# A change to a kernel

A Trainium2 kernel in raw Bass. Each change is traced through the code before it is run; then its result is given, and at the end why.

## The inputs

From the reference program:

~~~python
kernel_name = 'mk_flamingo_gated_d1_seqx_r2_c77b94'
~~~

The reference program's inputs, by name, type and shape:

~~~text
x: float32 [2, 2048, 512]
ctx_1024: float32 [2, 77, 512]
g_xattn: float32 [1]
g_ffn: float32 [1]
L0_xattn_Wq: float32 [512, 512]
L0_xattn_Wk: float32 [512, 512]
L0_xattn_Wv: float32 [512, 512]
L0_xattn_Wo: float32 [512, 512]
L0_ffn_w_gate: int32 [1536, 512]
L0_ffn_w_up: int32 [1536, 512]
L0_ffn_w_down: int32 [512, 1536]
~~~

## The kernel

This version passes the check below. Parts that the changes do not touch are left out, as marked.

~~~python
import concourse.bass as bass
from concourse import mybir
from contextlib import ExitStack
def flamingo_gated_block(
    nc: bass.Bass,
    x: bass.AP,
    x_t: bass.AP,
    ctx_t: bass.AP,
    g_xattn: bass.AP,
    g_ffn: bass.AP,
    wq_t: bass.AP,
    wk_t: bass.AP,
    wv_t: bass.AP,
    wo_t: bass.AP,
    w_gate_t: bass.AP,
    w_up_t: bass.AP,
    w_down_t: bass.AP,
    rs_row: bass.AP,
    x_mid: bass.AP,
    out: bass.AP,
):
    f32, f32r, i32 = mybir.dt.float32, mybir.dt.float32r, mybir.dt.int32
    ALU = mybir.AluOpType
    ACT = mybir.ActivationFunctionType
    AX = mybir.AxisListType
    P = 128
    B, SQ, D = x.shape
    SK = ctx_t.shape[1] // B
    HID = w_gate_t.shape[1]
    H, HD = 16, 32
    SCALE = HD ** -0.5
    NEG = -1e9
    EPS = 1e-5
    W_SCALE = 1.0 / 127.0
    KD = D // P
    TT = 4
    TB = TT * P
    NB = B * SQ // TB
    BPB = SQ // TB
    HG = P // HD
    G = H // HG
    GK = HG * SK
    UH = H // 2
    HK = UH * SK
    SH = 2 * (GK - 2 * P)
    CS = [0, P, 2 * P, 2 * P + SH, 3 * P + SH]
    CU = len(CS)
    NC = 2 * CU
    NV = 3 * G
    MH = HID // P
    EXACT = 2.0 ** 12
    NT = B * SQ // P
# ... lines 53 to 59 left out
    def t_base(n):
        return 4 + 12 * n
    V_AT = 4
    M_Q1 = V_AT + B
    def m_base(n):
        return M_Q1 + 4 + 12 * (n - 1) - (4 if isinstance(n, int) and n == NB else 0)
    def h_base(n):
        return 8 + 8 * (n - 1)
    T_P2 = t_base(NB)
    M_LAST = m_base(NB)
    M_P2 = M_LAST + 8
    H_LAST = h_base(NB - 1) + 4
    ctx = ExitStack()
    with ctx:
        def sb(name, shape, dt=f32, where=ctx):
            return where.enter_context(nc.sbuf_tensor(name, shape, dt))
        def sem(name):
            return ctx.enter_context(nc.semaphore(name))
# ... lines 78 to 95 left out
        wide_f = sb("wide_f", [1, 1])
        wide = sb("wide", [1, 1], i32)
        raw = sb("raw", [P, 3, KD, P * 2], i32)
        with ExitStack() as a1:
            wq = sb("wq", [P, 2, KD, D], f32r, a1)
            xT = sb("xT", [P, 2, KD, TB], f32r, a1)
            x_ln = sb("x_ln", [P, TT, D], f32, a1)
            wv_stage = sb("wv_stage", [P, KD, D], f32, a1)
        with ExitStack() as a2:
            wide_gu = sb("wide_gu", [P, KD, 2, HID], f32, a2)
        w_gu = sb("w_gu", [P, KD, 2 * HID], f32r)
        with ExitStack() as b1:
            qT = sb("qT", [P, 2, G, TB], f32r, b1)
            K = sb("K", [P, 2, B, G, GK], f32r, b1)
            e = sb("e", [P, 2, H, SK], f32, b1)
        with ExitStack() as b2:
            x2 = sb("x2", [P, 2, TT, D], f32, b2)
            xh = sb("xh", [P, TT, D], f32, b2)
            xT2 = sb("xT2", [P, 2, KD, TB], f32r, b2)
        with ExitStack() as b3:
            wide_x = sb("wide_x", [P, D], f32, b3)
            wide_xh = sb("wide_xh", [P, D], f32, b3)
            wide_xT = sb("wide_xT", [P, KD, P], f32, b3)
            wide_th = sb("wide_th", [P, 2, P], f32, b3)
            wide_h = sb("wide_h", [P, MH, P], f32, b3)
        sb("region_b", [P, 2 * G * TB + 2 * B * G * GK + 2 * H * SK])
        with ExitStack() as c0:
            wq_stage = sb("wq_stage", [P, KD, D], f32, c0)
            wk_stage = sb("wk_stage", [P, KD, D], f32, c0)
            ctx_stage = sb("ctx_stage", [P, KD, B * SK], f32, c0)
            avg = sb("avg", [P, P], f32, c0)
        with ExitStack() as c1:
            pT = sb("pT", [P, 2, NC, TB], f32r, c1)
            xs = sb("xs", [P, KD, TB], f32, c1)
        with ExitStack() as c2:
            wide_raw = sb("wide_raw", [P, KD * 2 * HID], i32, c2)
        hT = sb("hT", [P, 2, MH, TB], f32r)
        with ExitStack() as d1:
            V = sb("V", [P, 2, B, NV, P], f32r, d1)
        with ExitStack() as d2:
            wide_d = sb("wide_d", [P, MH, D], f32, d2)
        w_d = sb("w_d", [P, MH, D], f32r)
        with ExitStack() as e0:
            v_keys = sb("v_keys", [P, B, D], f32, e0)
            v_full = sb("v_full", [P, B, NV, P], f32, e0)
        with ExitStack() as e2:
            th = sb("th", [P, 2, TB], f32, e2)
            hid = sb("hid", [P, 2, TB], f32, e2)
        aT = sb("aT", [P, 2, G, TB], f32r)
        wo = sb("wo", [P, 2, KD, D], f32r)
        x_res = sb("x_res", [P, TT, D])
        psum = ctx.enter_context(nc.psum_tensor("psum", [P, 8, 512], f32))
        s_bank = [psum[:, 0:2, :], psum[:, 2:4, :]]
        t_bank = [psum[:, 4, :], psum[:, 5, :]]
        m_bank = [psum[:, 6, :], psum[:, 7, :]]
        consts_ready = sem("consts_ready")
        const_step = sem("const_step")
        half_ready = sem("half_ready")
        gates_in = sem("gates_in")
        gates_tanh = sem("gates_tanh")
        gate_ready = sem("gate_ready")
        wk_in, wv_in, wo_in = sem("wk_in"), sem("wv_in"), sem("wo_in")
        wq_in = [sem(f"wq_in{k}") for k in range(KD)]
        ctx_in = sem("ctx_in")
        w_hi = sem("w_hi")
        w_split, wo_split = sem("w_split"), sem("wo_split")
        k_zero, v_zero = sem("k_zero"), sem("v_zero")
        k_full, k_hi, k_split = sem("k_full"), sem("k_hi"), sem("k_split")
        v_in = [sem(f"v_in{b}") for b in range(B)]
        v_hi, v_split = sem("v_hi"), sem("v_split")
        x_in = [sem(f"x_in{t}") for t in range(TT)]
        xs_in = [sem(f"xs_in{k}") for k in range(KD)]
        rs_out, rsb_in = sem("rs_out"), sem("rsb_in")
        x_scaled, x_hi, x_lo = sem("x_scaled"), sem("x_hi"), sem("x_lo")
        avg_ready, wq_mean, wq_centred = sem("avg_ready"), sem("wq_mean"), sem("wq_centred")
        bn_done = sem("bn_done")
        stats_ready = sem("stats_ready")
        var_eps = sem("var_eps")
        rstd_ready = sem("rstd_ready")
        x_normed = sem("x_normed")
        dve_passed, pool_passed, sp_passed = sem("dve_passed"), sem("pool_passed"), sem("sp_passed")
        t_full, t_hi, t_free = sem("t_full"), sem("t_hi"), sem("t_free")
        m_full, m_hi, m_free = sem("m_full"), sem("m_hi"), sem("m_free")
        s0_full, s1_full = sem("s0_full"), sem("s1_full")
        mx0_done, mx1_done = sem("mx0_done"), sem("mx1_done")
        s0_shifted = sem("s0_shifted")
        nmx_ready = sem("nmx_ready")
        exp0_done, exp1_done = sem("exp0_done"), sem("exp1_done")
        sum_done = sem("sum_done")
        rden0_ready, rden1_ready = sem("rden0_ready"), sem("rden1_ready")
        p0_ready, p1_ready = sem("p0_ready"), sem("p1_ready")
        res_in = [sem(f"res_in{t}") for t in range(TT)]
        mid_out = [sem(f"mid_out{t}") for t in range(TT)]
        raw_in = [sem(f"raw_in{i}") for i in range(3)]
        raw_used = [sem(f"raw_used{i}") for i in range(3)]
        x2_in = [sem(f"x2_in{i}") for i in range(2)]
        bn2_done, stats2_ready = sem("bn2_done"), sem("stats2_ready")
        var2_eps, rstd2_ready = sem("var2_eps"), sem("rstd2_ready")
        x2_normed = sem("x2_normed")
        gu_full, tanh_done, gu_free = sem("gu_full"), sem("tanh_done"), sem("gu_free")
        silu_done = sem("silu_done")
        h_hi, h_lo = sem("h_hi"), sem("h_lo")
        w_max_done, w_top_done = sem("w_max_done"), sem("w_top_done")
        w_top_row = sem("w_top_row")
        top_done, wide_cmp = sem("top_done"), sem("wide_cmp")
        wide_ready = sem("wide_ready")
        wide_raw_in, wide_converted = sem("wide_raw_in"), sem("wide_converted")
        wide_x_in, wide_out = sem("wide_x_in"), sem("wide_out")
        wide_bn, wide_stats, wide_eps, wide_rstd = (sem(n) for n in ("wide_bn", "wide_stats", "wide_eps", "wide_rstd"))
        wide_normed, wide_t, wide_xt_ready = sem("wide_normed"), sem("wide_t"), sem("wide_xt_ready")
        wide_gu_full, wide_tanh, wide_silu = sem("wide_gu_full"), sem("wide_tanh"), sem("wide_silu")
        wide_hid, wide_down, wide_result = sem("wide_hid"), sem("wide_down"), sem("wide_result")
        out_done = [sem(f"out_done{i}") for i in range(2)]
        def raw_parts():
            gate = w_gate_t.rearrange("(k p) h -> p k h", p=P)
            up = w_up_t.rearrange("(k p) h -> p k h", p=P)
            down = w_down_t.rearrange("(k p) d -> p k d", p=P)
            parts = []
            for m in range(MH):
                c = slice(m * P, (m + 1) * P)
                parts.append(([(gate[:, :, c], slice(0, P)), (up[:, :, c], slice(P, 2 * P))],
                              w_gu[:, :, 2 * P * m:2 * P * (m + 1)]))
            for m in range(0, MH, 2):
                parts.append(([(down[:, m:m + 2, :], None)], w_d[:, m:m + 2, :]))
            return parts
        PARTS = raw_parts()
        def v_places():
            places = []
            for odd in range(2):
                for c in range(3):
                    start = CS[2 * odd + c]
                    for j in range(HG):
                        first = (odd * HG + j) * SK
                        lo = max(first, start)
                        hi = min(first + SK, start + (SH if 2 * odd + c == 2 else P))
                        if lo < hi:
                            places.append((odd, c, j, lo - start, lo - first, hi - lo))
            return places
        V_PLACES = v_places()
        P_PARTS = ((0, 4), (4, 4), (8, 2))
        def too_wide(eng):
            eng.wait_ge(wide_ready, 1)
            return eng.value_load(wide[0:1, 0:1], min_val=0, max_val=1) == 1
        def raw_copy(i):
            srcs, dst = PARTS[i]
            src = raw[:, i % 3]
            if len(srcs) == 1:
                src = src.rearrange("p k c -> p (k c)").rearrange("p (m d) -> p m d", d=D)
            return dst, src
        def raw_arrived(i):
            return 16 * sum(len(PARTS[j][0]) for j in range(i % 3, i + 1, 3))
# ... lines 247 to 249 left out
            def load_x(n, first=False):
                if not first:
                    sp.wait_ge(bn_done, 4 * n)
                    sp.sem_inc(sp_passed, 1)
                for t in range(TT):
                    rows = x_f[n, :, t, :] if isinstance(n, int) and n == 0 else x_rows[n, :, t, :]
                    sp.dma_start(x_ln[:, t, :], rows).then_inc(x_in[t], 16)
            def load_xs(n, first=False):
                for k in range(KD):
                    if not first:
                        sp.wait_ge(x_lo, 4 * (n - 2) + k + 1)
                        sp.sem_inc(sp_passed, 1)
                    sp.dma_start(xs[:, k, :], xt_f[n, :, k, :]).then_inc(xs_in[k], 16)
            def spread_rstd(n, first=False):
                sp.wait_ge(rstd_ready, n + 1)
                sp.sem_inc(sp_passed, 1)
                sp.dma_start(rs_row[n].rearrange("(p t) -> p t", t=TT), rstd[:, :]).then_inc(rs_out, 16)
                sp.wait_ge(rs_out, 16 * n)
                sp.sem_inc(sp_passed, 1)
                if not first:
                    sp.wait_ge(x_scaled, 4 * (n - 1))
                sp.sem_inc(sp_passed, 1)
                sp.dma_start(rsb[:, :], rs_row[n].unsqueeze(0).to_broadcast([P, TB])).then_inc(rsb_in, 16)
            def load_mid(n, slot):
                sp.dma_start(x2[:, slot], mid_f[n]).then_inc(x2_in[slot], 16)
# ... lines 275 to 322 left out
            def fetch(i):
                if i >= 3:
                    sp.wait_ge(raw_used[i % 3], i // 3)
                srcs, _ = PARTS[i]
                for src, cols in srcs:
                    if cols is None:
                        dst = raw[:, i % 3].rearrange("p k c -> p (k c)").rearrange("p (m d) -> p m d", d=D)
                    else:
                        dst = raw[:, i % 3, :, cols]
                    sp.dma_start(dst, src).then_inc(raw_in[i % 3], 16)
# ... lines 333 to 341 left out
            def store(n, slot):
                for t in range(TT):
                    sp.wait_ge(m_free, M_P2 + 4 * n + t + 1)
                    sp.dma_start(out_f[n, :, t, :], x2[:, slot, t, :]).then_inc(out_done[slot], 16)
# ... lines 346 to 369 left out
        def _(pool):
            steps = [0]
            def step(ins):
                steps[0] += 1
                ins.then_inc(const_step, 1)
                pool.wait_ge(const_step, steps[0])
            def select(t, pattern, base, channel, fill, op):
                step(nc.gpsimd.affine_select(out=t, in_=t, compare_op=op, fill=fill, base=base,
                                             pattern=pattern, channel_multiplier=channel))
            nc.gpsimd.memset(half[:, :], -0.5).then_inc(half_ready, 1)
            nc.gpsimd.memset(avg[:, :], 1.0 / D).then_inc(avg_ready, 1)
            step(nc.gpsimd.memset(ident[:, :], 0.0))
            select(ident[:, :], [[-1, P]], 0, 1, 1.0, ALU.not_equal)
            nc.gpsimd.memset(K[:, :, :, :, :].bitcast(f32), 0.0).then_inc(k_zero, 1)
            def rstd1(n):
                pool.wait_ge(stats_ready, 4 * n + 4)
                pool.sem_inc(pool_passed, 1)
                if not (isinstance(n, int) and n <= 1):
                    pool.wait_ge(rs_out, 16 * (n - 1))
                    pool.sem_inc(pool_passed, 1)
                nc.gpsimd.tensor_scalar(rstd[:, :], mv[:, :, 1], 1.0, EPS, ALU.mult, ALU.add).then_inc(var_eps, 1)
                pool.wait_ge(var_eps, n + 2)
                nc.gpsimd.tensor_tensor(rstd[:, :], rstd[:, :], half[:, :], ALU.pow).then_inc(rstd_ready, 1)
            def normalise0():
                nc.gpsimd.tensor_scalar(nmean[:, :], mv[:, :, 0], -1.0, 0.0, ALU.mult, ALU.add).then_inc(var_eps, 1)
                rstd1(0)
                pool.wait_ge(rstd_ready, 1)
                pool.sem_inc(pool_passed, 1)
                for t in range(TT):
                    nc.gpsimd.tensor_scalar(x_ln[:, t, :], x_ln[:, t, :], nmean[:, t:t + 1], rstd[:, t:t + 1],
                                            ALU.add, ALU.mult).then_inc(x_normed, 1)
            def x_scale(n):
                pool.wait_ge(rsb_in, 16 * n)
                for k in range(KD):
                    pool.wait_ge(xs_in[k], 16 * n)
                    nc.gpsimd.tensor_tensor(xs[:, k, :], xs[:, k, :], rsb[:, :], ALU.mult).then_inc(x_scaled, 1)
            def x_low_t(n, ks):
                for k in ks:
                    pool.wait_ge(x_hi, 4 * (n - 1) + k + 1)
                    nc.gpsimd.tensor_tensor(xT[:, 1, k, :], xs[:, k, :], xT[:, 0, k, :].bitcast(f32),
                                            ALU.subtract).then_inc(x_lo, 1)
            def probabilities(n, t):
                for u, (rden_ready, p_ready) in enumerate(((rden0_ready, p0_ready), (rden1_ready, p1_ready))):
                    hs = slice(u * UH, (u + 1) * UH)
                    pool.wait_ge(rden_ready, 4 * n + t + 1)
                    nc.gpsimd.tensor_tensor(e[:, t % 2, hs], e[:, t % 2, hs],
                                            rden[:, t % 2, hs].unsqueeze(2).to_broadcast([P, UH, SK]),
                                            ALU.mult).then_inc(p_ready, 1)
            pool.wait_ge(half_ready, 1)
            pool.wait_ge(stats_ready, 4)
            normalise0()
            step(nc.gpsimd.memset(causal[:, :, :], 0.0))
            nc.gpsimd.affine_select(out=causal[:, :, :], in_=causal[:, :, :], compare_op=ALU.is_ge, fill=NEG, base=0,
                                    pattern=[[0, HG], [-1, SK]], channel_multiplier=1).then_inc(consts_ready, 1)
            nc.gpsimd.memset(v_full[:, :, :, :], 0.0).then_inc(v_zero, 1)
            for j in range(2):
                pool.wait_ge(w_hi, KD + j + 1)
                ks = slice(2 * j, 2 * j + 2)
                nc.gpsimd.tensor_tensor(wo[:, 1, ks], x_res[:, ks, :], wo[:, 0, ks].bitcast(f32),
                                        ALU.subtract).then_inc(wo_split, 1)
            rstd1(1)
            probabilities(0, 0)
            x_scale(1)
            probabilities(0, 1)
            x_low_t(1, (0, 1))
            probabilities(0, 2)
            x_low_t(1, (2, 3))
            probabilities(0, 3)
            for b in range(1, B):
                pool.wait_ge(v_hi, b + 1)
                nc.gpsimd.tensor_tensor(V[:, 1, b], v_full[:, b], V[:, 0, b].bitcast(f32),
                                        ALU.subtract).then_inc(v_split, 1)
            def block(n):
                probabilities(n, 0)
                x_scale(n + 1)
                x_low_t(n + 1, (0, 1))
                probabilities(n, 1)
                x_low_t(n + 1, (2, 3))
                probabilities(n, 2)
                probabilities(n, 3)
            rstd1(2)
            with pool.Fori(1, NB - 2) as n:
                block(n)
                rstd1(n + 2)
            block(NB - 2)
            def rstd2(n):
                pool.wait_ge(stats2_ready, 4 * n + 4)
                pool.sem_inc(pool_passed, 1)
                nc.gpsimd.tensor_scalar(rstd[:, :], mv[:, :, 1], 1.0, EPS, ALU.mult, ALU.add).then_inc(var2_eps, 1)
                pool.wait_ge(var2_eps, n + 1)
                nc.gpsimd.tensor_tensor(rstd[:, :], rstd[:, :], half[:, :], ALU.pow).then_inc(rstd2_ready, 1)
            def convert(i):
                pool.wait_ge(raw_in[i % 3], raw_arrived(i))
                nc.gpsimd.tensor_copy(*raw_copy(i)).then_inc(raw_used[i % 3], 1)
            pool.wait_ge(m_full, m_base(NB - 1))
            for t in range(TT):
                probabilities(NB - 1, t)
                if t < 2:
                    convert(2 * t)
            convert(6)
            rstd2(0)
            for i in (8, 10):
                convert(i)
            pool.wait_ge(m_full, M_LAST + 4)
            def h_low(n, m):
                pool.wait_ge(h_hi, MH * n + m + 1)
                nc.gpsimd.tensor_tensor(hT[:, 1, m, :], hid[:, m % 2, :], hT[:, 0, m, :].bitcast(f32),
                                        ALU.subtract).then_inc(h_lo, 1)
            for m in range(MH):
                h_low(0, m)
                if m == 6:
                    rstd2(1)
            with pool.Fori(1, NB - 1) as n:
                for m in range(MH):
                    h_low(n, m)
                    if m == 6:
                        rstd2(n + 1)
            for m in range(MH):
                h_low(NB - 1, m)
            with pool.If(too_wide(pool)):
                with pool.Fori(0, NT) as n:
                    pool.wait_ge(wide_stats, n + 1)
                    pool.sem_inc(pool_passed, 1)
                    nc.gpsimd.tensor_scalar(rstd[:, 0:1], mv[:, 0, 1:2], 1.0, EPS, ALU.mult, ALU.add)\
                        .then_inc(wide_eps, 1)
                    pool.wait_ge(wide_eps, n + 1)
                    nc.gpsimd.tensor_tensor(rstd[:, 0:1], rstd[:, 0:1], half[:, 0:1], ALU.pow).then_inc(wide_rstd, 1)
        @block.scalar
        def _(act):
            act.dma_start(gates[:, 0:1], g_xattn).then_inc(gates_in, 16)
            act.dma_start(gates[:, 1:2], g_ffn).then_inc(gates_in, 16)
            act.wait_ge(gates_in, 32)
            nc.scalar.activation(gate_t[:, :], gates[:, :], ACT.Tanh).then_inc(gates_tanh, 1)
            def split_hi(arrived, dst, src, count=16):
                act.wait_ge(arrived, count)
                nc.scalar.activation(dst, src, ACT.Copy).then_inc(w_hi, 1)
            def k_high(m):
                act.wait_ge(k_full, m + 1)
                for j in range(HG):
                    rows = slice(j * HD, (j + 1) * HD)
                    last = nc.scalar.activation(K[rows, 0, :, m, j * SK:(j + 1) * SK],
                                                psum[rows, m, 0:B * SK].rearrange("p (b s) -> p b s", b=B),
                                                ACT.Copy)
                last.then_inc(k_hi, 1)
            def v_high(b):
                act.wait_ge(v_in[b], 16 * len(V_PLACES))
                nc.scalar.activation(V[:, 0, b], v_full[:, b], ACT.Copy).then_inc(v_hi, 1)
            def wo_high(j):
                split_hi(wo_in, wo[:, 0, 2 * j:2 * j + 2], x_res[:, 2 * j:2 * j + 2, :])
            def t_high(i, slot, dst, parts=4):
                act.wait_ge(t_full, i + 1)
                src = t_bank[slot % 2][:, 0:parts * P].rearrange("p (c n) -> p c n", c=parts)
                nc.scalar.activation(dst, src, ACT.Copy).then_inc(t_hi, 1)
            def x_high(i, t, dst=None):
                t_high(i, t, (xT if dst is None else dst)[:, 0, :, t * P:(t + 1) * P])
            def x_high_t(n, k):
                act.wait_ge(x_scaled, 4 * (n - 1) + k + 1)
                nc.scalar.activation(xT[:, 0, k, :], xs[:, k, :], ACT.Copy).then_inc(x_hi, 1)
            def p_high(n, t, r, at):
                first, parts = P_PARTS[r]
                t_high(t_base(n) + at, at, pT[:, 0, first:first + parts, t * P:(t + 1) * P], parts)
            def m_high(i, slot, dst):
                act.wait_ge(m_full, i + 1)
                nc.scalar.activation(dst, m_bank[slot % 2][:, :], ACT.Copy).then_inc(m_hi, 1)
            def exp0(n, t):
                act.wait_ge(s0_shifted, 4 * n + t + 1)
                nc.scalar.activation(e[:, t % 2, 0:UH, :], e[:, t % 2, 0:UH, :], ACT.Exp, scale=SCALE)\
                    .then_inc(exp0_done, 1)
            def exp1(n, t, between=None):
                act.wait_ge(nmx_ready, 4 * n + t + 1)
                for h in range(UH):
                    last = nc.scalar.activation(
                        e[:, t % 2, UH + h, :], s_bank[1][:, h // HG, (h % HG) * SK:(h % HG + 1) * SK], ACT.Exp,
                        bias=nmx[:, t % 2, h:h + 1], scale=SCALE, accum_out=den[:, t % 2, UH + h:UH + h + 1])
                    if h == UH // 2 - 1 and between is not None:
                        between()
                last.then_inc(exp1_done, 1)
# ... lines 547 to 553 left out
            split_hi(wq_centred, wq[:, 0, 3], wq_stage[:, 3, :], 4)
            act.wait_ge(k_zero, 1)
            for m in range(G):
                if m < 2:
                    k_high(2 * m)
                    k_high(2 * m + 1)
                else:
                    wo_high(m - 2)
                m_high(m, m, qT[:, 0, m, :])
            def convert(i):
                act.wait_ge(raw_in[i % 3], raw_arrived(i))
                nc.scalar.activation(*raw_copy(i), ACT.Copy).then_inc(raw_used[i % 3], 1)
            def step(n, first, query):
                def p(t, r):
                    p_high(n, t, r, 3 * t + r)
                    if r == 2 and not query:
                        if t == 0:
                            act.wait_ge(m_full, m_base(NB - 1))
                        convert((1, 3, 4, 5)[t])
                exp0(n, 0)
                if first:
                    exp1(n, 0)
                else:
                    def weighted(m):
                        m_high(m_base(n) + m, m, aT[:, 0, m, :])
                    weighted(0)
                    exp1(n, 0, lambda: weighted(1))
                    weighted(2)
                    weighted(3)
                    if query:
                        for k in range(KD):
                            x_high_t(n + 1, k)
                q_at = M_Q1 if first else m_base(n) + 8
                def q(m):
                    if query:
                        m_high(q_at + m, m, qT[:, 0, m, :])
                for t in (1, 2):
                    p(t - 1, 0)
                    exp0(n, t)
                    p(t - 1, 1)
                    exp1(n, t)
                    p(t - 1, 2)
                    if first:
                        x_high_t(1, 2 * t - 2)
                        x_high_t(1, 2 * t - 1)
                if first:
                    v_high(0)
                    exp0(n, 3)
                    q(0)
                    p(2, 0)
                    v_high(1)
                    p(2, 1)
                    exp1(n, 3)
                    q(1)
                    p(2, 2)
                    q(2)
                    p(3, 0)
                    p(3, 1)
                    q(3)
                    p(3, 2)
                else:
                    p(2, 0)
                    exp0(n, 3)
                    p(2, 1)
                    exp1(n, 3, lambda: q(0))
                    p(2, 2)
                    q(1)
                    q(2)
                    p(3, 0)
                    q(3)
                    p(3, 1)
                    p(3, 2)
            step(0, True, True)
            with act.Fori(1, NB - 1) as n:
                step(n, False, True)
            step(NB - 1, False, False)
            for m in range(G):
                m_high(M_LAST + m, m, aT[:, 0, m, :])
                if m == 1:
                    convert(7)
            x_high(T_P2, 0, xT2)
            x_high(T_P2 + 1, 1, xT2)
            convert(9)
            x_high(T_P2 + 2, 2, xT2)
            convert(11)
            x_high(T_P2 + 3, 3, xT2)
            act.wait_ge(m_full, M_LAST + 4)
            def tanh_gate(n, m):
                act.wait_ge(gu_full, MH * n + m + 1)
                nc.scalar.activation(th[:, m % 2, :], psum[:, 2 * (m % 2), :], ACT.Tanh, scale=0.5 * W_SCALE)\
                    .then_inc(tanh_done, 1)
            def h_high(n, m):
                act.wait_ge(gu_free, MH * n + m + 1)
                nc.scalar.activation(hT[:, 0, m, :], hid[:, m % 2, :], ACT.Copy).then_inc(h_hi, 1)
            def ffn(n, more, first=False):
                tanh_gate(n, 0)
                for m in range(MH):
                    if m + 1 < MH:
                        tanh_gate(n, m + 1)
                    h_high(n, m)
                    if first and MH + m < len(PARTS):
                        convert(MH + m)
                if more:
                    for t in range(TT):
                        x_high(T_P2 + 4 * n + 4 + t, t, xT2)
            ffn(0, True, True)
            with act.Fori(1, NB - 1) as n:
                ffn(n, True)
            ffn(NB - 1, False)
            with act.If(too_wide(act)):
                with act.Fori(0, NT) as n:
                    for m in range(MH):
                        act.wait_ge(wide_gu_full, MH * n + m + 1)
                        nc.scalar.activation(wide_th[:, m % 2, :], psum[:, 2 * (m % 2), 0:P], ACT.Tanh,
                                             scale=0.5 * W_SCALE).then_inc(wide_tanh, 1)
        @block.vector
        def _(dve):
            def stats(n, t):
                if t == 0 and not (isinstance(n, int) and n == 0):
                    dve.wait_ge(rstd_ready, n)
                dve.wait_ge(x_in[t], 16 * n + 16)
                nc.vector.bn_stats(bn[:, t, :], x_ln[:, t, :]).then_inc(bn_done, 1)
                dve.wait_ge(bn_done, 4 * n + t + 1)
                dve.sem_inc(dve_passed, 1)
                nc.vector.bn_aggr(mv[:, t, :], bn[:, t, :]).then_inc(stats_ready, 1)
            def split_lo(i, dst, src, hi):
                dve.wait_ge(w_hi, i)
                nc.vector.tensor_tensor(dst, src, hi.bitcast(f32), ALU.subtract).then_inc(w_split, 1)
            def t_low(i, slot, dst, hi, parts=4):
                dve.wait_ge(t_hi, i + 1)
                src = t_bank[slot % 2][:, 0:parts * P].rearrange("p (c n) -> p c n", c=parts)
                nc.vector.tensor_tensor(dst, src, hi.bitcast(f32), ALU.subtract).then_inc(t_free, 1)
            def x_low(i, t, of=None):
                of = xT if of is None else of
                c = slice(t * P, (t + 1) * P)
                t_low(i, t, of[:, 1, :, c], of[:, 0, :, c])
            def p_low(n, t, r, at):
                c = slice(t * P, (t + 1) * P)
                first, parts = P_PARTS[r]
                rr = slice(first, first + parts)
                t_low(t_base(n) + at, at, pT[:, 1, rr, c], pT[:, 0, rr, c], parts)
            def m_low(hi_count, slot, dst, hi):
                dve.wait_ge(m_hi, hi_count)
                nc.vector.tensor_tensor(dst, m_bank[slot % 2][:, :], hi.bitcast(f32), ALU.subtract)\
                    .then_inc(m_free, 1)
            def v_low(n, m):
                m_low(h_base(n) + m + 1, m, aT[:, 1, m, :], aT[:, 0, m, :])
            def q_low(hi_count, m):
                m_low(hi_count, m, qT[:, 1, m, :], qT[:, 0, m, :])
            def unit(u):
                return s_bank[u][:, :, 0:GK].rearrange("p g (h k) -> p g h k", h=HG)
            def shift(n, t):
                dve.wait_ge(s0_full, 4 * n + t + 1)
                nc.vector.reduce_max(mx[:, t % 2, 0:UH], unit(0), AX.X).then_inc(mx0_done, 1)
                dve.wait_ge(mx0_done, 4 * n + t + 1)
                for g in range(2):
                    last = nc.vector.tensor_tensor(
                        e[:, t % 2, g * HG:(g + 1) * HG, :], unit(0)[:, g],
                        mx[:, t % 2, g * HG:(g + 1) * HG].unsqueeze(2).to_broadcast([P, HG, SK]), ALU.subtract)
                last.then_inc(s0_shifted, 1)
                dve.wait_ge(s1_full, 4 * n + t + 1)
                nc.vector.reduce_max(mx[:, t % 2, UH:H], unit(1), AX.X).then_inc(mx1_done, 1)
                dve.wait_ge(mx1_done, 4 * n + t + 1)
                nc.vector.tensor_scalar(nmx[:, t % 2, :], mx[:, t % 2, UH:H], -SCALE, None, ALU.mult)\
                    .then_inc(nmx_ready, 1)
            def slot_free(n, t):
                if t >= 2:
                    dve.wait_ge(t_full, t_base(n) + 3 * (t - 1))
                else:
                    dve.wait_ge(t_full, t_base(n) - 3 + 3 * t)
            def denominator0(n, t):
                dve.wait_ge(exp0_done, 4 * n + t + 1)
                nc.vector.reduce_sum(den[:, t % 2, 0:UH], e[:, t % 2, 0:UH, :], AX.X).then_inc(sum_done, 1)
                dve.wait_ge(sum_done, 4 * n + t + 1)
                nc.vector.reciprocal(rden[:, t % 2, 0:UH], den[:, t % 2, 0:UH]).then_inc(rden0_ready, 1)
            def denominator1(n, t):
                dve.wait_ge(exp1_done, 4 * n + t + 1)
                nc.vector.reciprocal(rden[:, t % 2, UH:H], den[:, t % 2, UH:H]).then_inc(rden1_ready, 1)
            def residual(n, t):
                dve.wait_ge(m_full, m_base(n) + 5 + t)
                dve.wait_ge(res_in[t], 16 * n)
                nc.vector.scalar_tensor_tensor(x_res[:, t, :], m_bank[t % 2][:, :], gate_t[:, 0:1], x_res[:, t, :],
                                               ALU.mult, ALU.add).then_inc(m_free, 1)
            for t in range(TT):
                stats(0, t)
            def k_low(m):
                dve.wait_ge(k_hi, m + 1)
                for j in range(HG):
                    rows = slice(j * HD, (j + 1) * HD)
                    c = slice(j * SK, (j + 1) * SK)
                    last = nc.vector.tensor_tensor(K[rows, 1, :, m, c],
                                                   psum[rows, m, 0:B * SK].rearrange("p (b s) -> p b s", b=B),
                                                   K[rows, 0, :, m, c].bitcast(f32), ALU.subtract)
                last.then_inc(k_split, 1)
            def v_low_rows(b):
                dve.wait_ge(v_hi, b + 1)
                nc.vector.tensor_tensor(V[:, 1, b], v_full[:, b], V[:, 0, b].bitcast(f32), ALU.subtract)\
                    .then_inc(v_split, 1)
            def wq_low(k):
                split_lo(k + 1, wq[:, 1, k], wq_stage[:, k, :], wq[:, 0, k])
            dve.wait_ge(wq_mean, 1)
            for k in range(KD):
                dve.wait_ge(wq_in[k], 16)
                nc.vector.tensor_tensor(wq_stage[:, k, :], wq_stage[:, k, :], m_bank[1][:, :], ALU.subtract)\
                    .then_inc(wq_centred, 1)
            x_low(0, 0)
            x_low(1, 1)
            wq_low(0)
            wq_low(1)
            x_low(2, 2)
            x_low(3, 3)
            wq_low(2)
            wq_low(3)
            for m in range(G):
                if m < 2:
                    k_low(2 * m)
                    k_low(2 * m + 1)
                q_low(m + 1, m)
                stats(1, m)
            dve.wait_ge(gates_tanh, 1)
            nc.vector.tensor_scalar(gate_ffn[:, :], gate_t[:, 1:2], 0.5 * W_SCALE ** 3, None, ALU.mult)\
                .then_inc(gate_ready, 1)
            def stats2(n, slot, t, arrived):
                if t == 0:
                    dve.wait_ge(x2_in[slot], arrived)
                nc.vector.bn_stats(bn[:, t, :], x2[:, slot, t, :]).then_inc(bn2_done, 1)
                dve.wait_ge(bn2_done, 4 * n + t + 1)
                dve.sem_inc(dve_passed, 1)
                nc.vector.bn_aggr(mv[:, t, :], bn[:, t, :]).then_inc(stats2_ready, 1)
            def step(n, first, query, ahead):
                def p(t, r):
                    p_low(n, t, r, 3 * t + r)
                def res(t):
                    if not first:
                        residual(n, t)
                def st(t):
                    if ahead:
                        stats(n + 2, t)
                if not first:
                    slot_free(n, 0)
                shift(n, 0)
                if first:
                    def v_copy(b):
                        dve.wait_ge(m_full, V_AT + b + 1)
                        nc.vector.tensor_copy(v_keys[0:SK, b], m_bank[b % 2][0:SK, :]).then_inc(m_free, 1)
                    denominator0(n, 0)
                    v_copy(0)
                    denominator1(n, 0)
                else:
                    for m in range(G):
                        v_low(n, m)
                        if m == 0:
                            denominator0(n, 0)
                        if m == 1:
                            denominator1(n, 0)
                    slot_free(n, 1)
                q_at = 5 if first else h_base(n) + 5
                def q(m):
                    if query:
                        q_low(q_at + m, m)
                shift(n, 1)
                p(0, 0)
                denominator0(n, 1)
                p(0, 1)
                res(0)
                denominator1(n, 1)
                if first:
# ... lines 821 to 884 left out
            def normalise2(n, slot, tiles=range(TT)):
                dve.wait_ge(rstd2_ready, n + 1)
                for t in tiles:
                    nc.vector.tensor_scalar(xh[:, t, :], x2[:, slot, t, :], mv[:, t, 0:1], rstd[:, t:t + 1],
                                            ALU.subtract, ALU.mult).then_inc(x2_normed, 1)
            def hidden(n, m):
                dve.wait_ge(tanh_done, MH * n + m + 1)
                nc.vector.scalar_tensor_tensor(th[:, m % 2, :], th[:, m % 2, :], 1.0, psum[:, 2 * (m % 2), :],
                                               ALU.add, ALU.mult).then_inc(silu_done, 1)
                dve.wait_ge(silu_done, MH * n + m + 1)
                if m < 2:
                    if not (isinstance(n, int) and n == 0):
                        dve.wait_ge(h_lo, MH * n + m - 1)
                else:
                    dve.wait_ge(h_lo, MH * n + m - 1)
                nc.vector.tensor_tensor(hid[:, m % 2, :], th[:, m % 2, :], psum[:, 2 * (m % 2) + 1, :], ALU.mult)\
                    .then_inc(gu_free, 1)
            def result(n, slot, t):
                dve.wait_ge(m_full, M_P2 + 4 * n + t + 1)
                nc.vector.scalar_tensor_tensor(x2[:, slot, t, :], m_bank[t % 2][:, :], gate_ffn[:, 0:1],
                                               x2[:, slot, t, :], ALU.mult, ALU.add).then_inc(m_free, 1)
            def largest(i, weights):
                nc.vector.reduce_max(w_max[:, i:i + 1], weights.bitcast(f32), AX.XY, apply_absolute_value=True)\
                    .then_inc(w_max_done, 1)
# ... lines 909 to 962 left out
            with dve.If(too_wide(dve)):
# ... lines 964 to 969 left out
                with dve.Fori(0, NT) as n:
# ... lines 971 to 976 left out
                    nc.vector.tensor_scalar(wide_xh[:, :], wide_x[:, :], mv[:, 0, 0:1], rstd[:, 0:1],
                                            ALU.subtract, ALU.mult).then_inc(wide_normed, 1)
                    dve.wait_ge(wide_t, n + 1)
                    nc.vector.tensor_copy(wide_xT[:, :, :].rearrange("p k n -> p (k n)"), t_bank[0][:, :])\
# ... lines 981 to 993 left out
        def _(pe):
            def product(dst, terms):
                for j, (stat, mov) in enumerate(terms):
                    last = nc.tensor.matmul(dst, stat, mov, start=(j == 0), stop=(j == len(terms) - 1))
                return last
            CROSS = ((0, 0), (1, 0), (0, 1))
            def t_wait(i, always=False):
                if always or not (isinstance(i, int) and i < 2):
                    pe.wait_ge(t_free, i - 1)
            def m_wait(i):
                if not (isinstance(i, int) and i < 2):
                    pe.wait_ge(m_free, i - 1)
            def transpose_x(i, t, normed, ready, src):
                pe.wait_ge(ready, normed)
                t_wait(i)
                for k in range(KD):
                    last = nc.tensor.transpose(t_bank[t % 2][:, k * P:(k + 1) * P], src[:, t, k * P:(k + 1) * P],
                                               ident[:, :])
                last.then_inc(t_full, 1)
            def transpose_p(n, t, r, at):
                if r < 2:
                    pe.wait_ge((p0_ready, p1_ready)[r], 4 * n + t + 1)
                t_wait(t_base(n) + at)
                rows = e[:, t % 2].rearrange("p h k -> p (h k)")
                first, parts = P_PARTS[r]
                for j in range(parts):
                    u, c = divmod(first + j, CU)
                    start = u * HK + CS[c]
                    last = nc.tensor.transpose(t_bank[at % 2][:, j * P:(j + 1) * P], rows[:, start:start + P],
                                               ident[:, :])
                last.then_inc(t_full, 1)
            def query(i, m):
                m_wait(i)
                product(m_bank[m % 2][:, :],
                        [(wq[:, a, k, m * P:(m + 1) * P], xT[:, c, k, :]) for k in range(KD) for a, c in CROSS]
                        ).then_inc(m_full, 1)
# ... lines 1030 to 1044 left out
            def values(i, m, b, split):
                pe.wait_ge(t_free, split)
                m_wait(i)
                product(m_bank[m % 2][:, :],
                        [(V[:, a, b, 3 * m + c, :], pT[:, d, CU * (m // 2) + 2 * (m % 2) + c, :])
                         for c in range(3) for a, d in CROSS]
                        ).then_inc(m_full, 1)
            def project(i, t):
                m_wait(i)
                product(m_bank[t % 2][:, :],
                        [(aT[:, a, m, t * P:(t + 1) * P], wo[:, c, m, :]) for m in range(G) for a, c in CROSS]
                        ).then_inc(m_full, 1)
            pe.wait_ge(const_step, 2)
            def keys(m):
                product(psum[:, m, 0:B * SK],
                        [(wk_stage[:, k, m * P:(m + 1) * P], ctx_stage[:, k, :]) for k in range(KD)]
                        ).then_inc(k_full, 1)
# ... lines 1062 to 1082 left out
                def p(t, r):
                    transpose_p(n, t, r, 3 * t + r)
                def o(t):
                    project(base + 4 + t, t)
                def q(m):
                    if more:
                        query(q_at + m, m)
                scores(n, 0, b, masked, (2, 4) if first else (m_base(n) - 2, m_base(n)))
                if first:
                    pe.wait_ge(wv_in, 16)
                    def batch_values(b_of):
                        m_wait(V_AT + b_of)
                        product(m_bank[b_of % 2][0:SK, :],
                                [(ctx_stage[:, k, b_of * SK:(b_of + 1) * SK], wv_stage[:, k, :])
                                 for k in range(KD)]).then_inc(m_full, 1)
                    batch_values(0)
                    scores(n, 1, b, False)
                    p(0, 0)
                    p(0, 1)
                    batch_values(1)
                    p(0, 2)
                    scores(n, 2, b, False)
                    p(1, 0)
                    p(1, 1)
                    p(1, 2)
                    scores(n, 3, b, False)
                    pe.wait_ge(x_lo, 4)
                    q(0)
                    p(2, 0)
                    p(2, 1)
                    q(1)
                    p(2, 2)
                    q(2)
                    p(3, 0)
                    p(3, 1)
                    q(3)
                    p(3, 2)
                    return
                for m in range(G):
                    values(base + m, m, b_before, t_base(n) - 2 + min(m, 2))
                scores(n, 1, b, False)
                p(0, 0)
                p(0, 1)
                pe.wait_ge(m_free, base + 4)
                o(0)
                p(0, 2)
                if more:
                    o(1)
                scores(n, 2, b, False)
                p(1, 0)
                p(1, 1)
                o(2 if more else 1)
                p(1, 2)
                if more:
                    o(3)
                scores(n, 3, b, False)
                p(2, 0)
                p(2, 1)
                if more:
                    pe.wait_ge(x_lo, 4 * n + 4)
                else:
                    o(2)
                q(0)
                p(2, 2)
                if not more:
                    o(3)
                q(1)
                q(2)
                p(3, 0)
                q(3)
                p(3, 1)
                p(3, 2)
            step(0, 0, 0, True, True, True)
            pe.wait_ge(v_split, B)
            pe.wait_ge(wo_split, 2)
            for b in range(B):
                if b:
                    step(b * BPB, b, b - 1, True, False, True)
                with pe.Fori(b * BPB + 1, (b + 1) * BPB - (b == B - 1)) as n:
                    step(n, b, b, False, False, True)
            step(NB - 1, B - 1, B - 1, False, False, False)
            for m in range(G):
                values(M_LAST + m, m, B - 1, T_P2 - 2 + min(m, 2))
            for t in (0, 1):
                transpose_x(T_P2 + t, t, t + 1, x2_normed, xh)
            pe.wait_ge(m_free, M_LAST + 4)
            for t in range(TT):
                project(M_LAST + 4 + t, t)
                if t < 2:
                    transpose_x(T_P2 + 2 + t, 2 + t, 3 + t, x2_normed, xh)
            def gate_up(n, m, converted=False):
                if m < 2:
                    if not (isinstance(n, int) and n == 0):
                        pe.wait_ge(gu_free, MH * n + m - 1)
                else:
                    pe.wait_ge(gu_free, MH * n + m - 1)
                if converted:
                    pe.wait_ge(raw_used[m % 3], m // 3 + 1)
                for j in range(2):
                    c = (2 * m + j) * P
                    last = product(psum[:, 2 * (m % 2) + j, :],
                                   [(w_gu[:, k, c:c + P], xT2[:, a, k, :]) for k in range(KD) for a in range(2)])
                last.then_inc(gu_full, 1)
            def down(n, t):
                m_wait(M_P2 + 4 * n + t)
                terms = [(hT[:, a, m, t * P:(t + 1) * P], w_d[:, m, :]) for m in range(MH) for a in range(2)]
                for j, (stat, mov) in enumerate(terms):
                    if t == 0 and j % 2 == 0:
                        pe.wait_ge(h_lo, MH * n + j // 2 + 1)
                    last = nc.tensor.matmul(m_bank[t % 2][:, :], stat, mov, start=(j == 0), stop=(j == len(terms) - 1))
                last.then_inc(m_full, 1)
            def ffn(n, more, first=False):
                pe.wait_ge(t_free, T_P2 + 4 * n + 4)
                for m in range(MH):
                    gate_up(n, m, first)
                    if not more and m == MH - 3:
                        pe.wait_ge(w_top_done, 1)
                        nc.tensor.transpose(t_bank[0][0:1, 0:P], w_top[:, :], ident[:, :]).then_inc(w_top_row, 1)
                def xt(t):
                    if more:
                        transpose_x(T_P2 + 4 * n + 4 + t, t, 4 * n + 5 + t, x2_normed, xh)
                xt(0)
                xt(1)
                if first:
                    for slot in range(3):
                        pe.wait_ge(raw_used[slot], len(PARTS) // 3)
                down(n, 0)
                xt(2)
                xt(3)
                for t in range(1, TT):
                    down(n, t)
            ffn(0, True, True)
            with pe.Fori(1, NB - 1) as n:
                ffn(n, True)
            ffn(NB - 1, False)
            with pe.If(too_wide(pe)):
                with pe.Fori(0, NT) as n:
                    pe.wait_ge(wide_normed, n + 1)
                    for k in range(KD):
                        last = nc.tensor.transpose(t_bank[0][:, k * P:(k + 1) * P], wide_xh[:, k * P:(k + 1) * P],
                                                   ident[:, :])
                    last.then_inc(wide_t, 1)
                    pe.wait_ge(wide_xt_ready, n + 1)
                    for m in range(MH):
                        if m >= 2:
                            pe.wait_ge(wide_hid, MH * n + m - 1)
# ... lines 1229 to 1236 left out
def kernel(**inputs):
# ... lines 1238 to 1240 left out
    def t(name):
        return np.ascontiguousarray(np.asarray(inputs[name]).T)
# ... lines 1243 to 1255 left out
    args = [nc.dram_tensor(n, a.shape, mybir.dt.from_np(a.dtype), kind="ExternalInput").ap() for n, a in arrays.items()]
    args.append(nc.dram_tensor("rs_row", (8, 512), mybir.dt.float32, kind="Internal").ap())
    args.append(nc.dram_tensor("x_mid", (x.shape[0] * x.shape[1], x.shape[2]), mybir.dt.float32, kind="Internal").ap())
    args.append(nc.dram_tensor("out", x.shape, mybir.dt.float32, kind="ExternalOutput").ap())
# ... lines 1260 to 1263 left out
~~~

## The check

Each version is built for the chip and then run in the instruction-level simulator with its race detector on. The run must end, and the outputs must be finite and agree with the reference within bounds. A version can fail by a data race, a semaphore race, a deadlock, NaN or inf, wrong values, a read of memory that it has not written, or a refusal by the build. The simulator fills memory that was never written with NaN and refuses most reads of bytes that still belong to an earlier tile.

## Change 1, to the kernel above

~~~diff
--- before.py
+++ after.py
@@ -162,7 +162,8 @@
         k_zero, v_zero = sem("k_zero"), sem("v_zero")
         k_full, k_hi, k_split = sem("k_full"), sem("k_hi"), sem("k_split")
         v_in = [sem(f"v_in{b}") for b in range(B)]
-        v_hi, v_split = sem("v_hi"), sem("v_split")
+        v_hi = sem("v_hi")
+        v_split = [sem(f"v_split{b}") for b in range(B)]
         x_in = [sem(f"x_in{t}") for t in range(TT)]
         xs_in = [sem(f"xs_in{k}") for k in range(KD)]
         rs_out, rsb_in = sem("rs_out"), sem("rsb_in")
@@ -438,7 +439,7 @@
             for b in range(1, B):
                 pool.wait_ge(v_hi, b + 1)
                 nc.gpsimd.tensor_tensor(V[:, 1, b], v_full[:, b], V[:, 0, b].bitcast(f32),
-                                        ALU.subtract).then_inc(v_split, 1)
+                                        ALU.subtract).then_inc(v_split[b], 1)
             def block(n):
                 probabilities(n, 0)
                 x_scale(n + 1)
@@ -748,7 +749,7 @@
             def v_low_rows(b):
                 dve.wait_ge(v_hi, b + 1)
                 nc.vector.tensor_tensor(V[:, 1, b], v_full[:, b], V[:, 0, b].bitcast(f32), ALU.subtract)\
-                    .then_inc(v_split, 1)
+                    .then_inc(v_split[b], 1)
             def wq_low(k):
                 split_lo(k + 1, wq[:, 1, k], wq_stage[:, k, :], wq[:, 0, k])
             dve.wait_ge(wq_mean, 1)
@@ -1153,9 +1154,9 @@
                 p(3, 1)
                 p(3, 2)
             step(0, 0, 0, True, True, True)
-            pe.wait_ge(v_split, B)
             pe.wait_ge(wo_split, 2)
             for b in range(B):
+                pe.wait_ge(v_split[b], 1)
                 if b:
                     step(b * BPB, b, b - 1, True, False, True)
                 with pe.Fori(b * BPB + 1, (b + 1) * BPB - (b == B - 1)) as n:
~~~

### Trace

1. The hunks in order.
- Hunk 1: `v_split` becomes a list of B semaphores; `v_hi` stays one semaphore.
- Hunk 2 (Pool): the low half of `V[:, 1, b]`, for b in range(1, B), increments `v_split[b]`.
- Hunk 3 (Vector): `v_low_rows(b)` increments `v_split[b]`.
- Hunk 4 (PE): `pe.wait_ge(v_split, B)` goes; `pe.wait_ge(v_split[b], 1)` opens each trip of the static b loop. The wait on `wo_split` stays.

2. Sizes. `rs_row` is (8, 512) and TB = 512, so NB = 8. `batch_values(0)`, `batch_values(1)`, `v_high(0)`, `v_high(1)` and `q_at = 5` in `step` fit B = 2 with BPB = 4. The indices are then `v_split[0]` and `v_split[1]`, and the b loop is Python, so the list index is an int.

3. Does the extra semaphore exceed the space? Adding up the `sem(...)` names gives about 121 after the change. The Trainium skill's overview gives 256 per NeuronCore. No tensor is added.

4. Who increments each one? Pool's loop runs for b = 1 only and gives `v_split[1]` = 1. `v_split[0]` must come from Vector's `v_low_rows`. Its call lies in a part left out (step). The former total of B with Pool giving B - 1 leaves one increment for Vector, and `V[:, 1, 0]` has no other printed writer. A call with b = 0 is what the printed lines support. Each semaphore gets one increment from one engine, so no other increment can satisfy its wait.

5. Which V does PE read after each wait?
- b = 0: wait `v_split[0]` >= 1, then `pe.Fori(1, 4)`, with `step(n, 0, 0, ...)`. `values(base + m, m, b_before, ...)` reads `V[:, a, 0, ...]` at n = 1, 2, 3.
- b = 1: wait `v_split[1]` >= 1, then `step(4, 1, 0, ...)` reads V of batch 0; `pe.Fori(5, 7)` runs n = 5, 6 with batch 1.
- `step(7, 1, 1, ...)` and the final `values(M_LAST + m, m, B - 1, ...)` read batch 1, after both waits.
No read of `V[.., 1]` precedes the wait on `v_split[1]`. The first is at n = 5.

6. Is the high half covered too? ACT writes `V[:, 0, b]` and increments `v_hi`. Vector's low for 0 waits `v_hi` >= 1; Pool's for 1 waits `v_hi` >= 2. Each low half increments on completion, so each split wait carries its batch's ACT write. The zero columns come through `v_full`, which both halves read.

7. Can the narrower first wait expose something that the old one ordered? During n = 1 to 3 only Pool's `V[:, 1, 1]` subtraction is newly unordered against PE. It reads `v_full[:, 1]` and `V[:, 0, 1]` and writes `V[:, 1, 1]`. Earlier Pool work, such as `probabilities(0, 3)`, is reached through `p1_ready`, which `transpose_p(0, 3, 1, ...)` waits on at 4. PE's writes in this span are PSUM banks, which Pool does not touch.

8. What reuses those bytes? `v_keys` and `v_full` share with `th` and `hid`, whose printed writers are in the feed-forward phase. `tanh_gate` waits `gu_full`, which PE increments after all its b trips, hence after `v_split[1]`. `V` shares with `wide_d`, and the `w_d` conversions go to another allocation; the wide path starts only after the feed-forward. The order into the reuse remains.

9. Can the moved wait hang? Pool's increment of `v_split[1]` needs `v_hi` = 2 and `probabilities(0, 3)`, which depend on PE's step 0 only. Its place is before `rstd1(2)` and Pool's Fori. Then `v_split[0]` needs `v_hi` = 1 and Vector's step 0. PE has finished issuing step 0 before either wait, so no cycle forms. Holding PE less at n = 1 cannot block either producer.

10. Are there other users of the old name? The printed parts have none beyond the four edited ones. ACT's `v_high` uses `v_in` and `v_hi`. The left-out parts (scores, step, residual, ffn, kernel) cannot be read for this and are not guessed at.

11. Weighing. No fault was met. The riskiest new access is PE's read of `V[:, 1, 1]` at n = 5, since the wait at n = 1 no longer covers it; `pe.wait_ge(v_split[b], 1)` with b = 1, ahead of `step(4, 1, 0, ...)`, closes it. The forecast is that the version passes.

Verdict before the run: it passes the check (chance of passing: 95 in 100).

### Result

The version failed with a data race.

~~~text
RaceCondition: Single-core race (core 0)
WRITE(aT) without proper synchronization with prior op READ(v_full) which is Pool instruction #41, but this WRITE is only synchronized with Pool instructions through #40.
Prior Instruction I-636 :  PL TensorTensor wait:S[v_hi]>=2 out=[dt.float32r@V_set+4608:[[6144, 128], [1, 1536]]] in=[dt.float32@v_full_set+1536:[[3072, 128], [1, 1536]], dt.float32@V_set+1536:[[6144, 128], [1, 1536]]] op=AluOpType.subtract  update:S[v_split1]++1
Current Instruction I-1877 : DVE TensorTensor wait:S[m_hi]>=R[DVE_tmp_1874] out=[dt.float32r@aT_set+2560:[[4096, 128], [1, 512]]] in=[dt.float32@psum_set+3584:[[4096, 128], [1, 512]], dt.float32@aT_set+512:[[4096, 128], [1, 512]]] op=AluOpType.subtract  update:S[m_free]++1
~~~

## Trying a fix

The message sets Vector's I-1877, writing `aT_set+2560`, against Pool's I-636, number 41, reading `v_full_set+1536`; Vector is ordered only through Pool's 40. Stack `e0` and then `e2` close before `aT` is allocated, so `v_keys` (1024 elements), `v_full` (3072) and `aT` (4096) start on the same ground. `v_full[:, 1]` starts at 1024 + 1536 = 2560, where `aT[:, 1, 1]` starts; m = 1 to 3 cover it. The removed `pe.wait_ge(v_split, B)` carried Pool's read through PE's `m_full` and ACT's `m_hi` to `v_low`. With the wait per batch, n = 1 needs only `v_split[0]`. A repair must order Pool's read before `v_low` at m = 1. Waiting in Vector does so; moving PE's wait back would undo the change.

~~~diff
--- before.py
+++ after.py
@@ -699,4 +699,6 @@
                     .then_inc(m_free, 1)
             def v_low(n, m):
+                if m == 1:
+                    dve.wait_ge(v_split[B - 1], 1)
                 m_low(h_base(n) + m + 1, m, aT[:, 1, m, :], aT[:, 0, m, :])
             def q_low(hi_count, m):
~~~

Vector now waits for Pool's completed read before writing the overlapping `aT` bytes; m = 2 and 3 follow in order. ACT's high halves and m = 0 stay over `v_keys` and `v_full[:, 0]`, ordered through `v_split[0]`. Pool needs only ACT's `v_high(1)` and step 0's reciprocals, so no cycle appears. The semaphore stays at 1, so later repeats pass. The remaining risk is another overlap in left-out lines; it looks small. Chance of passing: 91 in 100.

The patched version passed the check.

The pass confirms the order that Vector's wait adds; the patched version was not run on a chip. It cures the fault and keeps the two semaphores. `v_low` now holds at m = 1, on every call, though `v_split[1]` rises once; one wait ahead of Vector's first `v_low` would also do. PE gains little from the looser wait: at n = 1 `values` with m = 3 waits in `m_wait` for the `m_free` of `v_low` at m = 1, and so for Pool's subtraction after all. "Pool needs only" is false: `x_low_t(1, ...)` waits on `x_hi` too. `v_keys[:, 1]` is ordered through `v_in[1]`, not `v_split[0]`. Vector's call of `v_low_rows` stands in left-out lines, so the part played by `v_split[0]` is inferred.

## Why change 1 failed

Engines run in parallel and order only by semaphores, as the Trainium skill's architecture overview states, so bytes that one engine reads may be reused by another only after a wait that carries their last read. The former wait for B splits, ahead of the first `values`, carried Pool's read to PE and on to Vector. A chip could overwrite `v_full` during the subtraction and spoil `V[:, 1, 1]`. That was not run, and depends on timing.

The trace in hindsight. Step 8 went wrong: "`v_keys` and `v_full` share with `th` and `hid`, whose printed writers are in the feed-forward phase." It stopped at the next `ExitStack`, although `e2` closes too and `aT = sb("aT", [P, 2, G, TB], f32r)` follows at the same base. Adding 4096 + 12288 = 16384 bytes would have shown the fit. "The order into the reuse remains" is therefore false. Step 8 also treats `w_d` as clear of `V`, but `w_d` is allocated after `d1` and `d2` close and starts at V's base; its conversions are safe because they come after the last `values`, for which ACT waits on `m_full`.

Step 7 asked what the old wait ordered, but tested only PE's own accesses and did not follow PE's `m_full` to ACT's `m_high` and Vector's `m_low`. It had already named the unordered Pool read, half of the racing pair. Step 11 accordingly ranked PE's read of `V[:, 1, 1]` as riskiest, which is indeed closed and stays so in the patched version.

Step 9's "depend on PE's step 0 only" is false: `v_high(1)` also waits on the loads behind `v_in[1]`, and `x_scale(1)`, ahead of Pool's subtraction, waits on `rsb_in` and `xs_in`. Step 10 lists `residual` among the left-out parts; Vector's `residual` is printed in full and does not use `v_split`. Of the deciding steps, 5 and 6 hold.

To carry over. When a wait on one engine is narrowed or moved, list every access that it ordered transitively for other engines, including reads of the producer's source buffer. Check all later allocations over those bytes, past every closed stack, by adding up the bytes.
